# A change to a kernel

A Trainium2 kernel in raw Bass. Each change is traced through the code before it is run; then its result is given, and at the end why.

## The inputs

From the reference program:

~~~python
kernel_name = 'mk_pixart_seq_d4_seqx_r8_5ee1e1'
~~~

The reference program's inputs, by name, type and shape:

~~~text
x: float32 [16, 128, 128]
cond_1024: float32 [16, 128]
ctx_1024: float32 [16, 77, 128]
mask_BxS2_bf1: bool [16, 77]
mask_SxS_bk0: bool [128, 128]
L0_xcond_W_mod: float32 [128, 768]
L0_xcond_b_mod: float32 [768]
L0_xcond_W_qkv: float32 [128, 384]
L0_xcond_b_qkv: float32 [384]
L0_xcond_W_proj: float32 [128, 128]
L0_xcond_b_proj: float32 [128]
L0_xcond_W_qc: float32 [128, 128]
L0_xcond_b_qc: float32 [128]
L0_xcond_W_kvc: float32 [128, 256]
L0_xcond_b_kvc: float32 [256]
L0_xcond_W_cproj: float32 [128, 128]
L0_xcond_b_cproj: float32 [128]
L0_xcond_W_mlp1: float32 [128, 512]
L0_xcond_b_mlp1: float32 [512]
L0_xcond_W_mlp2: float32 [512, 128]
L0_xcond_b_mlp2: float32 [128]
L1_xcond_adaln_w: float32 [128, 768]
L1_xcond_adaln_b: float32 [768]
L1_xcond_qkv_w: float32 [128, 384]
L1_xcond_qkv_b: float32 [384]
L1_xcond_sa_proj_w: float32 [128, 128]
L1_xcond_sa_proj_b: float32 [128]
L1_xcond_q_w: float32 [128, 128]
L1_xcond_q_b: float32 [128]
L1_xcond_kv_w: float32 [128, 256]
L1_xcond_kv_b: float32 [256]
L1_xcond_ca_proj_w: float32 [128, 128]
L1_xcond_ca_proj_b: float32 [128]
L1_xcond_fc1_w: float32 [128, 512]
L1_xcond_fc1_b: float32 [512]
L1_xcond_fc2_w: float32 [512, 128]
L1_xcond_fc2_b: float32 [128]
L2_xcond_ln1_w: float32 [256, 128]
L2_xcond_ln1_b: float32 [256]
L2_xcond_ln2_w: float32 [256, 128]
L2_xcond_ln2_b: float32 [256]
L2_xcond_ln3_w: float32 [256, 128]
L2_xcond_ln3_b: float32 [256]
L2_xcond_qkv_w: float32 [384, 128]
L2_xcond_sa_out_w: float32 [128, 128]
L2_xcond_q_w: float32 [128, 128]
L2_xcond_k_w: float32 [128, 128]
L2_xcond_v_w: float32 [128, 128]
L2_xcond_ca_out_w: float32 [128, 128]
L2_xcond_ffn_w1: float32 [512, 128]
L2_xcond_ffn_b1: float32 [512]
L2_xcond_ffn_w2: float32 [128, 512]
L2_xcond_ffn_b2: float32 [128]
L3_xcond_adaLN_W: float32 [128, 1152]
L3_xcond_adaLN_b: float32 [1152]
L3_xcond_norm1_w: float32 [128]
L3_xcond_qkv_W: float32 [128, 384]
L3_xcond_attn_out_W: float32 [128, 128]
L3_xcond_normc_w: float32 [128]
L3_xcond_cq_W: float32 [128, 128]
L3_xcond_ck_W: float32 [128, 128]
L3_xcond_cv_W: float32 [128, 128]
L3_xcond_co_W: float32 [128, 128]
L3_xcond_norm2_w: float32 [128]
L3_xcond_mlp_W1: float32 [128, 512]
L3_xcond_mlp_b1: float32 [512]
L3_xcond_mlp_W2: float32 [512, 128]
L3_xcond_mlp_b2: float32 [128]
~~~

## The kernel

This version passes the check below. Parts that the changes do not touch are left out, as marked.

~~~python
from contextlib import ExitStack
import numpy as np
import concourse.bass as bass
from concourse import mybir
ALU = mybir.AluOpType
ACT = mybir.ActivationFunctionType
AX = mybir.AxisListType
F32 = mybir.dt.float32
BF16 = mybir.dt.bfloat16
U8 = mybir.dt.uint8
B, N, D = 16, 128, 128
H, HD = 16, 8
C = 77
FF = 512
NC = FF // D
GB = 2
GROUPS = B // GB
TOK = GB * N
HG = 4
NHG = H // HG
PARTS = 3
STACK = (3, 2, 1)
LOADS = 32 * len(STACK)
VT, VW = 6, 32
ONE_AT = 24
TILE_HEADS = [[0, 1, 2], [3, 4, 5], [6, 7, 8], [9, 10, 11], [12, 13], [14, 15]]
OUT_HEADS = [TILE_HEADS[t][k] for k in range(3) for t in range(4)] + [12, 14, 13, 15]
SCALE = float(HD) ** -0.5
BIG = 3.3895313892515355e38
SELF, CROSS, MLP = range(3)
def phase(kind, layer, **more):
    p = dict(kind=kind, layer=layer, mod=None, gate=None, bias=None, qk=None, rope=None, mask=False, eps=0,
             gelu=None)
    p.update(more)
    return p
PHASES = [
# ... lines 37 to 49 left out
NMOD, NGATE, NBIAS, NLAYER, NROPE = 10, 7, 8, 4, 3
NEXT = dict(unit=0, att=0, mlp=0, rope=0, gated=0, cross=0)
for p_ in PHASES:
    p_.update({k + "0": v for k, v in NEXT.items()})
    NEXT["unit"] += GROUPS
    NEXT["att"] += GROUPS * (p_["kind"] != MLP)
    NEXT["mlp"] += GROUPS * (p_["kind"] == MLP)
    NEXT["rope"] += GROUPS * (p_["rope"] is not None)
    NEXT["gated"] += GROUPS * (p_["gate"] is not None)
    NEXT["cross"] += GROUPS * (p_["kind"] == CROSS)
class Unit:
    def __init__(self, p, i, parity):
        self.p, self.i, self.par = p, i, parity
        self.kind, self.layer = p["kind"], p["layer"]
        self.T = N if self.kind == SELF else C
        self.attends = self.kind != MLP
    def n(self, sort="unit"):
        return self.p[sort + "0"] + self.i
    def seq(self, b=0):
        return GB * self.i + b
def static(n):
    if 0 <= n < GROUPS * len(PHASES):
        return Unit(PHASES[n // GROUPS], n % GROUPS, n % 2)
    return None
class Rows:
    def __init__(self, n, i, parity):
        self.number, self.i, self.par = n, i, parity
    def n(self):
        return self.number
    def seq(self, b=0):
        return GB * self.i + b
def alone(unit, n):
    last = n + 3 < GROUPS * len(PHASES)
    unit(*[static(m) for m in (n - 1, n, n + 1, n + 2)], Rows(n + 3, (n + 3) % GROUPS, (n + 3) % 2) if last else None)
def run(eng, unit):
    for k, p in enumerate(PHASES):
        first = GROUPS * k
        if p is PHASES[-1]:
            for n in range(first, first + GROUPS + 1):
                alone(unit, n)
            return
        alone(unit, first)
        alone(unit, first + 1)
        with eng.Fori(1, GROUPS // 2 - 1) as pair:
            for odd in range(2):
                third = pair * 2 + (odd + 3)
                unit(*[Unit(p, pair * 2 + (odd + m), (odd + m) % 2) for m in (-1, 0, 1, 2)],
                     Rows(third + first, third % GROUPS if odd else third, (odd + 3) % 2))
        alone(unit, first + GROUPS - 2)
        alone(unit, first + GROUPS - 1)
VC = VT * VW
WQ, WK, WV, WO, CQ, CK, CV, CO, W1, W2, WEND = np.cumsum([0, D, D, VC, D, D, D, VC, D, FF, FF]).tolist()
def build(nc, x, cond_t, ctx_tok, ctx_t, w, wrot, modw, modb, gatew, gateb, normw, colb, rowb, rowv, mlpb,
          smask, cmask, cmask_t, ident, identb, jmask4, sel, ropec, ropes, out):
    with ExitStack() as ctx:
        def sb(name, shape, dt=F32):
            return ctx.enter_context(nc.sbuf_tensor(name, shape, dt))
        X = sb("X", [N, B, D])
        W = sb("W", [D, NLAYER, WEND])
        WR = sb("WR", [D, NROPE, 2, D])
        SCL = sb("SCL", [D, NMOD, B])
        SHF = sb("SHF", [D, NMOD, B])
        CTXT = sb("CTXT", [D, B * C])
        CTXN = sb("CTXN", [D, B * C])
        COLB = sb("COLB", [D, 8])
        ROWB = sb("ROWB", [N, NBIAS, D])
        ROWV = sb("ROWV", [N, 8, VC])
        MLPB = sb("MLPB", [D, NLAYER, NC])
        ID = sb("ID", [N, N])
        IDB = sb("IDB", [N, N], BF16)
        J4 = sb("J4", [N, HG])
        SEL = sb("SEL", [N, GB * NHG, N], BF16)
        RC = sb("RC", [D, NROPE, 2 * TOK])
        RS = sb("RS", [D, NROPE, 2 * TOK])
        SM = sb("SM", [N, N], BF16)
        CM = sb("CM", [N, B, C], BF16)
        CMT = sb("CMT", [C, B])
        ONE = sb("ONE", [N, N], BF16)
        NHALF = sb("NHALF", [N, B])
        EPS = sb("EPS", [N, len(PHASES) * GROUPS * GB])
        LSC = sb("LSC", [D, len(PHASES), B])
        LSH = sb("LSH", [D, len(PHASES), B])
        XN = sb("XN", [N, GB, D])
        ST = sb("STAT", [N, GB, 6])
        HOLD = sb("HOLD", [N, 1])
        HELD = sb("HELD", [N, 1])
        MV = sb("MV", [N, GB, 2])
        VE = sb("VE", [N, GB])
        RSTD = sb("RSTD", [N, GB])
        XNT = sb("XNT", [D, 2, TOK])
        GATE = sb("GATE", [N, 2, GB, D])
        CG = sb("CG", [D, 2, GB * C])
        CMG = sb("CMG", [N, 2, GB, C], BF16)
        CMTG = sb("CMTG", [C, 2, GB])
        WORK = sb("WORK", [D, 4, 2 * TOK])
        QKT, T1, T2, R1 = [WORK[:, k, :] for k in range(4)]
        PT = sb("PT", [D, PARTS, 2 * TOK], BF16)
        QH = sb("QH", [N, 2, H, TOK], BF16)
        KH = sb("KH", [N, 2, H * TOK], BF16)
        VX = sb("VX", [N, 2, GB, VC])
        VXC = sb("VXC", [N, 2, GB, VC])
        MX = sb("MX", [N, GB * H])
        MHL = sb("MHL", [N, 2, N // 2], BF16)
        MBD = sb("MBD", [N, 2, HG, N], BF16)
        PR = sb("PR", [N, GB, H * N])
        HT = sb("HT", [D, 2, NC, TOK])
        OSA = sb("OSA", [N, GB, 3 * N])
        OSB = sb("OSB", [N // 2, GB, 2 * N])
        RDEN = sb("RDEN", [N, H])
        OQ = sb("OQ", [N, GB, D])
        OT = sb("OT", [D, GB, N])
        YT = sb("YT", [N, 2, GB, D])
        CRAW = PR[:, 0, :].rearrange("p (b d) -> p b d", b=B)
        GATEW = HT[:, :, :, :].rearrange("p u c t -> p (u c t)")[:, 0:NGATE * D]
        G = WORK[0:B, :, :].rearrange("p a t -> p (a t)")[:, 0:2 * NGATE * D].rearrange("p (a c) -> p a c", a=2)
        MODW = sb("MODW", [D, 2, NMOD * D])
        CST = sb("CST", [C, B, 6])
        CMV = sb("CMV", [C, B, 2])
        CVE = sb("CVE", [C, 2, B])
        CS = sb("CS", [D, 2, B])
        CT = sb("CT", [D, 3, B])
        MODB = sb("MODB", [D, 2 * NMOD])
        NORMW = sb("NORMW", [D, 3])
        MU8 = sb("MU8", [N, N + B], U8)
        CM8 = sb("CM8", [1, B * C], U8)
        gate_dram = nc.dram_tensor("gate_rows", (B, NGATE * D), F32, kind="Internal").ap()
        q_dram = nc.dram_tensor("q_parts", (2, PARTS, D, TOK), BF16, kind="Internal").ap()
        ks_dram = nc.dram_tensor("k_parts", (2, PARTS, D, TOK), BF16, kind="Internal").ap()
        kc_dram = nc.dram_tensor("k_context_parts", (2, PARTS, D, GB * C), BF16, kind="Internal").ap()
        SC = ctx.enter_context(nc.psum_tensor("SC", [N, 4, 512], F32))
        POA = ctx.enter_context(nc.psum_tensor("POA", [N, 512], F32))
        POB = ctx.enter_context(nc.psum_tensor("POB", [N, 512], F32))
        TP = ctx.enter_context(nc.psum_tensor("TP", [N, 2, 512], F32))
        TR, PY = TP[:, 0, :], TP[:, 1, :]
        PYOT = PY[:, 2 * D:3 * D]
        PYM = PY[:, 3 * D:3 * D + N // 2].bitcast(BF16)
# ... lines 186 to 191 left out
        names = ("cond_in mods_in gatew_in small_in modb_in rows_in ctx_in ctxt_in const_in wrot_in gate_out gate_in out_done "
# ... lines 193 to 195 left out
                 "qk_psum v_psum rope_parts rotated part1 rest1 part2 part3 parts_out qk_in v_ready "
                 "s_psum mx_ready neg_hi neg_ready m_psum mbd_ready st_psum p_ready o_psum oa_ready ob_ready "
                 "tr_psum rden_ready oq_ready ot_psum ot_ready y_psum yt_ready gated x_ready h_psum h_ready").split()
        S = {k: ctx.enter_context(nc.semaphore("s_" + k)) for k in names}
        x_in = [ctx.enter_context(nc.semaphore(f"s_x_in{i}")) for i in range(4)]
        w_in = [ctx.enter_context(nc.semaphore(f"s_w_in{i}")) for i in range(NLAYER)]
        block = ctx.enter_context(nc.Block())
        NCONST, NSMALL = 6, 5
        per_bank = 512 // C
        CBANKS = [(lo, min(lo + per_bank, B)) for lo in range(0, B, per_bank)]
        def wait(eng, name, value):
            if not isinstance(value, int) or value > 0:
                eng.wait_ge(S[name], value)
        def wl(layer, at, width=D):
            return W[:, layer, at:at + width]
        def weights(u):
            return (WQ, WK, WV, WO) if u.kind == SELF else (CQ, CK, CV, CO)
        def width(u):
            return TOK + GB * u.T
        def k_dram(u):
            return ks_dram if u.kind == SELF else kc_dram
        @block.sync
        def _(sp):
# ... lines 219 to 229 left out
            sp.wait_ge(S["kh_zero"], 1)
            def ahead(*values):
                return [v if isinstance(v, int) else sp.to_reg(v) for v in values]
            def stack(u):
                a = u.n("att")
                loaded, split, left, used = ahead(LOADS * a, a + 1, 32 * (a + 1), 4 * (a - 1))
                wait(sp, "qk_in", loaded)
                wait(sp, "part3", split)
# ... lines 238 to 250 left out
            def gates(u):
                if u.p["gate"] is not None:
                    used, last = ahead(u.n() - 1 + GROUPS, 16 * u.n("gated"))
                    wait(sp, "x_ready", used)
                    wait(sp, "gate_in", last)
                    at = u.p["gate"] * D
                    sp.dma_start(GATE[:, u.par, :, :],
                                 gate_dram[bass.ds(u.seq(), GB), at:at + D].partition_broadcast(N))\
                      .then_inc(S["gate_in"], 16)
            def unit(prev, u, nxt, nxt2, rows):
                if nxt2 and nxt2.attends:
                    stack(nxt2)
                if nxt:
                    gates(nxt)
                if prev and prev.p is PHASES[-1]:
                    wait(sp, "x_ready", *ahead(prev.n() + 1 + GROUPS))
                    sp.dma_start(out[bass.ds(prev.seq(), GB)].rearrange("b t d -> t b d"),
                                 X[:, bass.ds(prev.seq(), GB), :]).then_inc(S["out_done"], 16)
# ... lines 269 to 278 left out
        def _(act):
# ... lines 280 to 300 left out
            def normed(u):
                wait(act, "xnt_psum", u.n() + 1)
                for b in range(GB):
                    row = bass.ds(GB * u.n() + b, 1)
                    act.activation(XNT[:, u.par, b * N:b * N + N], TR[:, b * N:b * N + N], ACT.Identity,
                                   bias=shifts[:, row], scale=scales[:, row]).then_inc(S["xnt_ready"], 1)
            def first_part(u):
                a, end = u.n("att"), width(u)
                wait(act, "parts_out", 32 * a)
                if u.p["rope"] is not None:
                    wait(act, "rotated", u.n("rope") + 1)
                    act.activation(PT[:, 0, 0:end], QKT[:, 0:end], ACT.Copy).then_inc(S["part1"], 1)
# ... lines 313 to 321 left out
            def second_part(u):
                a, end = u.n("att"), width(u)
                wait(act, "rest1", a + 1)
                act.activation(PT[:, 1, 0:end], R1[:, 0:end], ACT.Copy).then_inc(S["part2"], 1)
            def transposed(u, b):
                wait(act, "ot_psum", 2 * u.n("att") + b + 1)
                act.activation(OT[:, b, :], PYOT, ACT.Copy).then_inc(S["ot_ready"], 1)
            def probabilities(u, k):
                b, pr = divmod(k, 2)
                more = {}
                if u.p["mask"] and u.kind == CROSS:
                    more = dict(bias=CMTG[:, u.par, b:b + 1])
                wait(act, "st_psum", 4 * u.n("att") + k + 1)
                act.activation(PR[0:u.T, b, pr * 1024:pr * 1024 + 1024], SC[0:u.T, 2:4, :],
                               ACT.Exp, **more).then_inc(S["p_ready"], 1)
            def outputs(u, b):
                wait(act, "o_psum", 2 * u.n("att") + b + 1)
                act.activation(OSA[:, b, :], POA[:, 0:3 * N], ACT.Copy).then_inc(S["oa_ready"], 1)
            def hidden(u):
                f = ACT.Gelu if u.p["gelu"] == "erf" else ACT.Gelu_apprx_tanh
                for c in range(NC):
                    wait(act, "h_psum", NC * u.n("mlp") + c + 1)
                    act.activation(HT[:, u.par, c, :], SC[:, c, 0:TOK], f,
                                   bias=MLPB[:, u.layer, c:c + 1]).then_inc(S["h_ready"], 1)
            def unit(prev, u, nxt, nxt2, rows):
                late = prev and prev.attends
                now = u and u.attends
                soon = nxt and nxt.attends
                lone = nxt and not soon and now
                ahead = nxt2 and nxt2.attends
                if now:
                    if u.p["mask"] and u.kind == CROSS:
                        wait(act, "cm_ready", 2 * (u.i + 1))
                    probabilities(u, 0)
                if ahead:
                    first_part(nxt2)
                turned = ahead and nxt2.p["rope"] is not None
                if late and not turned:
                    transposed(prev, 0)
                if now:
                    probabilities(u, 1)
                if ahead:
                    second_part(nxt2)
                if late and turned:
                    transposed(prev, 0)
                if now:
                    probabilities(u, 2)
                if late:
                    transposed(prev, 1)
                if now:
                    outputs(u, 0)
                    probabilities(u, 3)
                if rows and not lone:
                    if nxt and not soon:
                        hidden(nxt)
                    normed(rows)
                if now:
                    outputs(u, 1)
                if lone or not rows:
                    if nxt and not soon:
                        hidden(nxt)
                    if rows:
# ... lines 384 to 390 left out
            for k, (lo, hi) in enumerate(CBANKS):
                act.wait_ge(S["ct_psum"], k + 1)
                act.activation(CTXN[:, C * lo:C * hi], SC[:, k, 0:C * (hi - lo)], ACT.Copy).then_inc(S["ct_ready"], 1)
            alone(unit, -1)
            run(act, unit)
        @block.gpsimd
        def _(pool):
            def hold():
                return pool.tensor_tensor(HELD[:, :], NHALF[:, 0:1], NHALF[:, 0:1], ALU.mult)
# ... lines 400 to 419 left out
            def moments(u):
                n = u.n()
                wait(pool, "ln_moments", n + 1)
                pool.tensor_tensor(VE[:, :], MV[:, :, 1], EPS[:, bass.ds(n * GB, GB)], ALU.add).then_inc(S["var_eps"], 1)
                wait(pool, "var_eps", n + 1)
                pool.tensor_tensor(RSTD[:, :], VE[:, :], NHALF[:, 0:GB], ALU.pow).then_inc(S["rstd_ready"], 1)
            def context(u):
                wait(pool, "v_psum", u.n("att"))
                hold()
                src = CTXN if u.layer == 0 else CTXT
                pool.tensor_copy(CG[:, u.par, :], src[:, bass.ds(C * u.seq(), GB * C)]).then_inc(S["cg_ready"], 1)
            def third_part(u):
                a, end = u.n("att"), width(u)
                wait(pool, "part2", a + 1)
                pool.tensor_tensor(PT[:, 2, 0:end], R1[:, 0:end], PT[:, 1, 0:end], ALU.subtract)\
                    .then_inc(S["part3"], 1)
            def masks(u):
                wait(pool, "p_ready", 4 * (u.n("att") - 1))
                hold()
                pool.tensor_copy(CMG[:, u.par, :, :], CM[:, bass.ds(u.seq(), GB), :]).then_inc(S["cm_ready"], 1)
                pool.tensor_copy(CMTG[:, u.par, :], CMT[:, bass.ds(u.seq(), GB)]).then_inc(S["cm_ready"], 1)
            def add(u):
                mine = bass.ds(u.seq(), GB)
                wait(pool, "yt_ready", u.n() + 1)
                if u.p["gate"] is not None:
                    wait(pool, "gate_in", 16 * (u.n("gated") + 1))
                    pool.tensor_tensor(YT[:, u.par, :, :], YT[:, u.par, :, :], GATE[:, u.par, :, :], ALU.mult)\
                        .then_inc(S["gated"], 1)
                    wait(pool, "gated", u.n("gated") + 1)
                pool.tensor_tensor(X[:, mine, :], X[:, mine, :], YT[:, u.par, :, :], ALU.add).then_inc(S["x_ready"], 1)
            def unit(prev, u, nxt, nxt2, rows):
                if nxt and nxt.kind == CROSS and nxt.p["mask"]:
                    masks(nxt)
                if rows:
                    moments(rows)
                if nxt2 and nxt2.attends:
                    third_part(nxt2)
                if nxt2 and nxt2.kind == CROSS:
                    context(nxt2)
                if prev:
                    add(prev)
# ... lines 461 to 481 left out
        def _(dve):
# ... lines 483 to 513 left out
            for n, p in enumerate(PHASES):
                if p["mod"] is not None:
                    if n and PHASES[n - 1]["mod"] is not None:
                        runs[-1][2] += 1
                    else:
# ... lines 519 to 522 left out
            def stats(u):
                n = u.n()
                wait(dve, "x_ready", n + 1)
                for b in range(GB):
                    ins = dve.bn_stats(ST[:, b, :], X[:, bass.ds(u.seq(b), 1), :])
                ins.then_inc(S["ln_stats"], 1)
                wait(dve, "ln_stats", n + 1)
                dve.tensor_copy(HOLD[:, :], ST[:, 0, 0:1])
                for b in range(GB):
                    ins = dve.bn_aggr(MV[:, b, :], ST[:, b, :])
                ins.then_inc(S["ln_moments"], 1)
            def normalise(u):
                n = u.n()
                wait(dve, "rstd_ready", n + 1)
                wait(dve, "xnt_psum", n)
                for b in range(GB):
                    ins = dve.tensor_scalar(XN[:, b, :], X[:, bass.ds(u.seq(b), 1), :], MV[:, b, 0:1],
                                            RSTD[:, b:b + 1], ALU.subtract, ALU.mult)
                ins.then_inc(S["xn_ready"], 1)
            def residual(u):
                n = u.n()
                wait(dve, "y_psum", n + 1)
                wait(dve, "x_ready", n - 1 + GROUPS)
                y = PY[:, 0:GB * D].rearrange("p (b d) -> p b d", b=GB)
                if u.p["bias"] is None:
                    dve.tensor_copy(YT[:, u.par, :, :], y).then_inc(S["yt_ready"], 1)
                else:
                    row = ROWB[:, u.p["bias"]:u.p["bias"] + 1, :].to_broadcast([N, GB, D])
                    dve.tensor_tensor(YT[:, u.par, :, :], y, row, ALU.add).then_inc(S["yt_ready"], 1)
            def v_tiles(u):
                a = u.n("att")
                wait(dve, "v_psum", a + 1)
                dst = VX if u.kind == SELF else VXC
                k = u.p["att0"] // GROUPS
                dve.tensor_tensor(dst[0:u.T, u.par, :, :], POA[0:u.T, 0:GB * VC].rearrange("p (b c) -> p b c", b=GB),
                                  ROWV[0:u.T, k:k + 1, :].to_broadcast([u.T, GB, VC]), ALU.add)\
                   .then_inc(S["v_ready"], 1)
            def rotate(u):
                a, end, r = u.n("att"), width(u), u.p["rope"]
                wait(dve, "qk_psum", a + 1)
                dve.tensor_tensor(T1[:, 0:end], POB[:, 0:end], RC[:, r, 0:end], ALU.mult)\
                   .then_inc(S["rope_parts"], 1)
                dve.tensor_tensor(T2[:, 0:end], TR[:, 0:end], RS[:, r, 0:end], ALU.mult)\
                   .then_inc(S["rope_parts"], 1)
                wait(dve, "rope_parts", 2 * (u.n("rope") + 1))
                dve.tensor_tensor(QKT[:, 0:end], T1[:, 0:end], T2[:, 0:end], ALU.add).then_inc(S["rotated"], 1)
            def rest(u):
                a, end = u.n("att"), width(u)
                wait(dve, "part1", a + 1)
                wait(dve, "part3", a)
                if u.p["qk"] is None:
                    src = POB if u.p["rope"] is None else QKT
                    dve.tensor_tensor(R1[:, 0:end], src[:, 0:end], PT[:, 0, 0:end], ALU.subtract)\
                       .then_inc(S["rest1"], 1)
                    return
                for k, (lo, hi) in enumerate(((0, TOK), (TOK, end))):
                    c = u.p["qk"] + k
                    last = dve.scalar_tensor_tensor(out=R1[:, lo:hi], in0=POB[:, lo:hi], scalar=COLB[:, c:c + 1],
                                                    in1=PT[:, 0, lo:hi], op0=ALU.add, op1=ALU.subtract)
                last.then_inc(S["rest1"], 1)
            def maxima(u, k):
                wait(dve, "s_psum", 4 * u.n("att") + k + 1)
                bank = SC[:, 0:2, 0:HG * u.T].rearrange("p g (h k) -> p g h k", h=HG)
                dve.tensor_reduce(MX[:, 8 * k:8 * k + 8].rearrange("p (g h) -> p g h", g=2), bank, AX.X, ALU.max)\
                   .then_inc(S["mx_ready"], 1)
            def divide(u, b):
                k = 2 * u.n("att") + b
                wait(dve, "tr_psum", k + 1)
                dve.reciprocal(RDEN[:, :], sums).then_inc(S["rden_ready"], 1)
                wait(dve, "rden_ready", k + 1)
                dve.tensor_tensor(OQ[:, b, 0:96].rearrange("p (i t d) -> p i t d", i=3, t=4), own_a,
                                  RDEN[:, 0:12].rearrange("p (i t) -> p i t", i=3).unsqueeze(3)
                                  .to_broadcast([N, 3, 4, HD]), ALU.mult)
                dve.tensor_tensor(OQ[:, b, 96:128].rearrange("p (i t d) -> p i t d", i=2, t=2), own_b,
                                  RDEN[:, 12:16].rearrange("p (i t) -> p i t", i=2).unsqueeze(3)
                                  .to_broadcast([N, 2, 2, HD]), ALU.mult).then_inc(S["oq_ready"], 1)
            def outputs(u, b):
                wait(dve, "o_psum", 2 * u.n("att") + b + 1)
                dve.tensor_copy(OSB[:, b, :], POB[0:N // 2, 0:2 * N]).then_inc(S["ob_ready"], 1)
            def negated(u):
                a = u.n("att")
                wait(dve, "mx_ready", 4 * (a + 1))
                dve.tensor_scalar(MHL[:, 0, 0:GB * H], MX[:, :], -1.0, None, ALU.mult).then_inc(S["neg_hi"], 1)
                wait(dve, "neg_hi", a + 1)
                dve.scalar_tensor_tensor(out=MHL[:, 1, 0:GB * H], in0=MX[:, :], scalar=-1.0, in1=MHL[:, 0, 0:GB * H],
                                         op0=ALU.mult, op1=ALU.subtract).then_inc(S["neg_ready"], 1)
            def spread(u):
                a = u.n("att")
                wait(dve, "m_psum", a + 1)
                dve.tensor_tensor(MBD[:, u.par, :, :], PYM.unsqueeze(1).to_broadcast([N, HG, N]),
                                  J4[:, :].unsqueeze(2).to_broadcast([N, HG, N]), ALU.mult).then_inc(S["mbd_ready"], 1)
            def unit(prev, u, nxt, nxt2, rows):
                late = prev and prev.attends
                now = u and u.attends
                soon = nxt and nxt.attends
                ahead = nxt2 and nxt2.attends
                if rows:
                    stats(rows)
                if soon:
                    v_tiles(nxt)
                turned = ahead and nxt2.p["rope"] is not None
                if turned:
                    rotate(nxt2)
                if late and not turned:
                    divide(prev, 0)
                if soon:
                    maxima(nxt, 0)
                if ahead:
                    rest(nxt2)
                if late:
                    divide(prev, 0 if turned else 1)
                if rows:
                    normalise(rows)
                if soon:
                    maxima(nxt, 1)
                if late and turned:
                    divide(prev, 1)
                if now:
                    outputs(u, 0)
                if soon:
                    maxima(nxt, 2)
                if prev:
                    residual(prev)
                if soon:
                    maxima(nxt, 3)
                    negated(nxt)
                if now:
                    outputs(u, 1)
                if soon:
                    spread(nxt)
            alone(unit, -3)
            dve.wait_ge(S["gatew_in"], 32)
            for k, (lo, hi) in enumerate(((0, 4 * D), (4 * D, NGATE * D))):
                dve.wait_ge(S["g_psum"], k + 1)
                dve.tensor_tensor(G[:, 1, lo:hi], (POA, POB)[k][0:B, 0:hi - lo], G[:, 0, lo:hi], ALU.add)\
                   .then_inc(S["g_ready"], 1)
            dve.wait_ge(S["small_in"], 16 * NSMALL)
            dve.wait_ge(S["const_set"], 5)
            for dst, src in ((SM[:, :], MU8[:, 0:N]), (CMT[:, :], MU8[0:C, N:N + B]),
                             (CM[0:1, :, :], CM8[:, :].rearrange("p (b c) -> p b c", b=B))):
                dve.tensor_scalar(dst, src, -1.0, BIG, ALU.add, ALU.mult).then_inc(S["mask_ready"], 1)
            for k in (0, 2, 4, 6):
                dve.tensor_scalar(COLB[:, k:k + 1], COLB[:, k:k + 1], SCALE, None, ALU.mult).then_inc(S["mask_ready"], 1)
            dve.wait_ge(S["const_in"], 16 * NCONST)
            dve.wait_ge(S["rows_in"], 32)
            dve.wait_ge(S["const_set"], 9)
            dve.wait_ge(S["gate_out"], 16)
            alone(unit, -2)
            dve.wait_ge(S["cmoments"], 1)
            dve.wait_ge(S["crstd"], 1)
            for b in range(B):
                last = dve.tensor_scalar(CRAW[0:C, b, :], CRAW[0:C, b, :], CMV[:, b, 0:1], CVE[:, 1, b:b + 1],
                                         ALU.subtract, ALU.mult)
            last.then_inc(S["cn_ready"], 1)
            alone(unit, -1)
            run(dve, unit)
        @block.tensor
        def _(pe):
            def mm(o, l, r, start=True, stop=True, **more):
                return pe.matmul(o, l, r, start=start, stop=stop, **more)
            pe.wait_ge(S["cond_ready"], 1)
            for part in range(2):
                pe.wait_ge(S["mods_in"], 32)
                if part:
                    pe.wait_ge(S["mod_step"], 1)
                for k in range(NMOD):
                    at = part * 256 + k * B
                    last = mm(PY[:, at:at + B], MODW[:, part, k * D:k * D + D], CS[:, 0 if k < 4 else 1, :])
                last.then_inc(S["mod_psum"], 1)
            pe.wait_ge(S["gatew_in"], 32)
            mm(POA[0:B, 0:4 * D], CS[:, 0, :], GATEW[:, 0:4 * D]).then_inc(S["g_psum"], 1)
            mm(POB[0:B, 0:3 * D], CS[:, 1, :], GATEW[:, 4 * D:7 * D]).then_inc(S["g_psum"], 1)
            pe.wait_ge(S["const_in"], 16 * NCONST)
            def normed(u):
                wait(pe, "xnt_ready", GB * u.n())
                wait(pe, "xn_ready", u.n() + 1)
                for b in range(GB):
                    last = pe.transpose(TR[:, b * N:b * N + N], XN[:, b, :], ID[:, :])
                last.then_inc(S["xnt_psum"], 1)
            def source(u):
                return XNT[:, u.par, :] if u.kind == SELF else CG[:, u.par, :]
            def project_v(u):
                wait(pe, "oa_ready", 2 * (u.n("att") - 1))
                if u.kind == CROSS:
                    wait(pe, "cg_ready", u.n("cross") + 1)
                for b in range(GB):
                    last = mm(POA[0:u.T, b * VC:b * VC + VC], source(u)[:, b * u.T:b * u.T + u.T],
                              wl(u.layer, weights(u)[2], VC))
                last.then_inc(S["v_psum"], 1)
            def project_qk(u):
                wq, wk = [wl(u.layer, k) for k in weights(u)[:2]]
                x, end = XNT[:, u.par, :], width(u)
                src = x
                if u.kind == CROSS:
                    src = (CTXN if u.layer == 0 else CTXT)[:, bass.ds(C * u.seq(), GB * C)]
                wait(pe, "xnt_ready", GB * (u.n() + 1))
                wait(pe, "ob_ready", 2 * (u.n("att") - 2))
                if isinstance(u.i, int) and u.i == 0:
                    layer = u.layer
                    pe.wait_ge(w_in[layer], 16)
                    pe.wait_ge(S["wq_scaled"], 2 * layer + 2 if layer < 2 else 2 * NLAYER + NROPE)
                    if u.kind == CROSS:
                        pe.wait_ge(S["ctxt_in"], 16)
                last = mm(POB[:, 0:TOK], wq, x)
                last = mm(POB[:, TOK:end], wk, src)
                if u.p["rope"] is not None:
                    mm(TR[:, 0:TOK], WR[:, u.p["rope"], 0, :], x)
                    last = mm(TR[:, TOK:end], WR[:, u.p["rope"], 1, :], src)
                last.then_inc(S["qk_psum"], 1)
            def keys(u, h, b):
                k = KH[:, u.par, 0:H * GB * u.T].rearrange("p (h t) -> p h t", h=H)
                return k[:, h, b * u.T:b * u.T + u.T]
            def scores(u, k):
                b, a = k // 2, u.n("att")
                if k == 0:
                    wait(pe, "qk_in", LOADS * (a + 1))
                    if u.p["mask"] and u.kind == CROSS:
                        wait(pe, "cm_ready", 2 * (u.i + 1))
                wait(pe, "mx_ready", 4 * a + k)
                masked = u.p["mask"]
                for bank in range(2):
                    g = 2 * (k % 2) + bank
                    whole = SC[:, bank, 0:HG * u.T].rearrange("p (h k) -> p h k", h=HG)
                    if masked and u.kind == SELF:
                        mm(whole, IDB[:, :], SM[:, :].unsqueeze(1).to_broadcast([N, HG, N]), stop=False,
                           skip_group_check=True)
                    elif masked:
                        mm(whole, ONE[:, :], CMG[:, u.par, b:b + 1, :].to_broadcast([N, HG, C]), stop=False,
                           skip_group_check=True)
                    for j in range(HG):
                        last = mm(whole[:, j, :], QH[:, u.par, HG * g + j, b * N:b * N + N], keys(u, HG * g + j, b),
                                  start=not masked, skip_group_check=masked)
                last.then_inc(S["s_psum"], 1)
            def shifted(u, k):
                b, pr = divmod(k, 2)
                a = u.n("att")
                wait(pe, "p_ready", 4 * a + k)
                masked = u.p["mask"] and u.kind == SELF
                for bank in range(2):
                    g = 2 * pr + bank
                    dst = SC[0:u.T, 2 + bank, :].rearrange("p (h q) -> p h q", h=HG)
                    if masked:
                        mm(dst, SM[:, :], IDB[:, :].unsqueeze(1).to_broadcast([N, HG, N]), stop=False,
                           skip_group_check=True)
                    else:
                        mm(dst, SEL[:, NHG * b + g, 0:u.T], MBD[:, u.par, :, :], stop=False, skip_group_check=True)
                    for j in range(HG):
                        last = mm(dst[:, j, :], keys(u, HG * g + j, b), QH[:, u.par, HG * g + j, b * N:b * N + N],
                                  start=False, stop=not masked, skip_group_check=True)
                    if masked:
                        last = mm(dst, SEL[:, NHG * b + g, 0:u.T], MBD[:, u.par, :, :], start=False, skip_group_check=True)
                last.then_inc(S["st_psum"], 1)
            def values(u, b):
                wait(pe, "p_ready", 4 * u.n("att") + 2 * b + 2)
                v = (VX if u.kind == SELF else VXC)[:, u.par, b, :]
                for t, heads in enumerate(TILE_HEADS):
                    bank, row = (POA, t) if t < 4 else (POB, t - 4)
                    n = len(heads) * N
                    last = mm(bank[VW * row:VW * row + VW, 0:n], v[:, VW * t:VW * t + VW],
                              PR[:, b, heads[0] * N:heads[0] * N + n])
                last.then_inc(S["o_psum"], 1)
            def to_rows(u, b):
                k = 2 * u.n("att") + b
                wait(pe, "oa_ready", k + 1)
                wait(pe, "ob_ready", k + 1)
                for i in range(3):
                    pe.transpose(TR[:, i * N:i * N + N], OSA[:, b, i * N:i * N + N], ID[:, :])
                for i in range(2):
                    at = 3 * N + i * N // 2
                    last = pe.transpose(TR[:, at:at + N // 2], OSB[:, b, i * N:i * N + N], ID[0:N // 2, 0:N // 2])
                last.then_inc(S["tr_psum"], 1)
            def to_features(u, b):
                wait(pe, "oq_ready", 2 * u.n("att") + b + 1)
                pe.transpose(PYOT, OQ[:, b, :], ID[:, :]).then_inc(S["ot_psum"], 1)
            def project_out(u, b):
                wait(pe, "ot_ready", 2 * u.n("att") + b + 1)
                last = mm(PY[:, b * D:b * D + D], OT[:, b, :], wl(u.layer, weights(u)[3]))
                if b == GB - 1:
                    last.then_inc(S["y_psum"], 1)
            def hidden(u, chunks):
                for c in chunks:
                    wait(pe, "h_ready", NC * (u.n("mlp") - 1) + c + 1)
                    mm(SC[:, c, 0:TOK], wl(u.layer, W1 + c * D), XNT[:, u.par, :]).then_inc(S["h_psum"], 1)
            def mlp_out(u):
                wait(pe, "h_ready", NC * (u.n("mlp") + 1))
                wait(pe, "yt_ready", u.n())
                for b in range(GB):
                    for c in range(NC):
                        last = mm(PY[:, b * D:b * D + D], HT[:, u.par, c, b * N:b * N + N], wl(u.layer, W2 + c * D),
                                  start=c == 0, stop=c == NC - 1)
                last.then_inc(S["y_psum"], 1)
            def unit(prev, u, nxt, nxt2, rows):
                late = prev and prev.attends
                now = u and u.attends
                soon = nxt and nxt.attends
                ahead = nxt2 and nxt2.attends
                turned = ahead and nxt2.p["rope"] is not None
                if ahead:
                    project_qk(nxt2)
                if now:
                    wait(pe, "mbd_ready", u.n("att") + 1)
                    shifted(u, 0)
                if nxt and not soon and not now:
                    wait(pe, "xnt_ready", GB * (nxt.n() + 1))
                    hidden(nxt, range(NC))
                if late:
                    if nxt2:
                        wait(pe, "xnt_ready", GB * (nxt2.n() + 1))
                    if not turned:
                        to_rows(prev, 0)
                if soon:
                    if u and not now:
                        wait(pe, "h_ready", NC * (u.n("mlp") + 1))
                    scores(nxt, 0)
                if late and not turned:
                    wait(pe, "yt_ready", prev.n())
                    to_features(prev, 0)
                if now:
                    shifted(u, 1)
                if late and turned:
                    wait(pe, "rope_parts", 2 * (nxt2.n("rope") + 1))
                    to_rows(prev, 0)
                if late and not turned:
                    project_out(prev, 0)
                    to_rows(prev, 1)
                if soon:
                    scores(nxt, 1)
                if late and turned:
                    wait(pe, "yt_ready", prev.n())
                    to_features(prev, 0)
                if now:
                    shifted(u, 2)
                if late and turned:
                    project_out(prev, 0)
                    to_rows(prev, 1)
                if now:
                    if soon:
                        wait(pe, "v_ready", nxt.n("att") + 1)
                    if ahead:
                        wait(pe, "rest1", nxt2.n("att") + 1)
                    values(u, 0)
                if late:
                    to_features(prev, 1)
                if soon:
                    scores(nxt, 2)
                if now:
                    shifted(u, 3)
                if late:
                    project_out(prev, 1)
                if u and not now:
                    mlp_out(u)
                lone = nxt and not soon and now
                if rows and not lone:
                    if ahead and not late:
                        wait(pe, "rest1", nxt2.n("att") + 1)
                    normed(rows)
                if soon:
                    scores(nxt, 3)
                if now:
                    wait(pe, "oa_ready", 2 * u.n("att") + 1)
                    wait(pe, "ob_ready", 2 * u.n("att") + 1)
                    values(u, 1)
                if soon:
                    wait(pe, "neg_ready", nxt.n("att") + 1)
                    pe.transpose(PYM, MHL[:, :, :].rearrange("p a c -> p (a c)"), IDB[:, :]).then_inc(S["m_psum"], 1)
                if ahead:
                    project_v(nxt2)
                if lone:
                    wait(pe, "xnt_ready", GB * (nxt.n() + 1))
                    hidden(nxt, range(NC))
                    if rows:
                        normed(rows)
            alone(unit, -3)
            pe.wait_ge(S["mod_step"], 3)
            pe.wait_ge(S["g_ready"], 2)
            pe.wait_ge(S["const_set"], 9)
            alone(unit, -2)
            pe.wait_ge(S["cn_ready"], 1)
            for k, (lo, hi) in enumerate(CBANKS):
                for b in range(lo, hi):
                    last = pe.transpose(SC[:, k, C * (b - lo):C * (b - lo + 1)], CRAW[0:C, b, :], ID[0:C, 0:C])
                last.then_inc(S["ct_psum"], 1)
            pe.wait_ge(S["ct_ready"], len(CBANKS))
            alone(unit, -1)
            run(pe, unit)
def kernel(**inputs):
    import ml_dtypes
    import concourse.bacc as bacc
    from concourse.bass_utils import run_bass_kernel_spmd
    t = {k: np.asarray(v) for k, v in inputs.items()}
    L = [{k[9:]: v for k, v in t.items() if k.startswith(f"L{n}_xcond_")} for n in range(4)]
    a, b, c, d = L
    def cut(m, n):
        return m[..., n * D:(n + 1) * D]
    by_width = np.arange(D).reshape(H, HD).T.reshape(-1)
    swap = np.arange(D).reshape(H, 2, HD // 2)[:, ::-1].reshape(-1)[by_width]
    outs = np.concatenate([np.arange(h * HD, h * HD + HD) for h in OUT_HEADS])
    def tiles(m, one=0.0):
        r = np.zeros(m.shape[:-1] + (VT, VW), m.dtype)
        for k, heads in enumerate(TILE_HEADS):
            r[..., k, 0:HD * len(heads)] = m[..., heads[0] * HD:(heads[-1] + 1) * HD]
        r[..., ONE_AT] = one
        return r.reshape(m.shape[:-1] + (VC,))
    def blocks(wt):
        return np.concatenate([wt[k * D:k * D + D] for k in range(NC)], axis=1)
    def layer(q, k, v, o, cq, ck, cv, co, w1, w2):
        return np.concatenate([q[:, by_width], k[:, by_width], tiles(v), o[outs], cq[:, by_width], ck[:, by_width],
                               tiles(cv), co[outs], w1, blocks(w2)], axis=1)
    qkv2 = c["qkv_w"].T
    w = np.stack([
        layer(*[cut(a["W_qkv"], n) for n in range(3)], a["W_proj"], a["W_qc"], cut(a["W_kvc"], 0), cut(a["W_kvc"], 1),
              a["W_cproj"], a["W_mlp1"], a["W_mlp2"]),
        layer(*[cut(b["qkv_w"], n) for n in range(3)], b["sa_proj_w"], b["q_w"], cut(b["kv_w"], 0), cut(b["kv_w"], 1),
              b["ca_proj_w"], b["fc1_w"], b["fc2_w"]),
        layer(*[cut(qkv2, n) for n in range(3)], c["sa_out_w"].T, c["q_w"].T, c["k_w"].T, c["v_w"].T,
              c["ca_out_w"].T, c["ffn_w1"].T, c["ffn_w2"].T),
        layer(*[cut(d["qkv_W"], n) for n in range(3)], d["attn_out_W"], d["cq_W"], d["ck_W"], d["cv_W"],
# ... lines 940 to 961 left out
    rowv = np.stack([tiles(m, 1.0) for m in (cut(a["b_qkv"], 2), cut(a["b_kvc"], 1), cut(b["qkv_b"], 2),
                                             cut(b["kv_b"], 1))] + [tiles(np.zeros(D, np.float32), 1.0)] * 4)
    mlpb = np.stack([x.reshape(NC, D).T for x in (a["b_mlp1"], b["fc1_b"], c["ffn_b1"], d["mlp_b1"])], axis=1)
    row = np.arange(N)
    jmask4 = (row[:, None] % HG == np.arange(HG)).astype(np.float32)
    sel = np.repeat((row[:, None] % (N // 2) // HG == np.arange(GB * NHG))[:, :, None], N, axis=2)\
        .astype(ml_dtypes.bfloat16)
    half = HD // 2
# ... lines 970 to 973 left out
    pos[0] = np.tile(tok, 2 * GB)
    pos[1, :TOK] = np.tile(tok, GB)
    pos[1, TOK:TOK + GB * C] = np.tile(np.arange(C), GB)
    pos[2] = np.tile(tok % (N // 2), 2 * GB)
# ... lines 978 to 990 left out
    args = {k[3:]: nc.dram_tensor(k, v.shape, mybir.dt.from_np(v.dtype), kind="ExternalInput").ap()
            for k, v in arrays.items()}
    out = nc.dram_tensor("out", (B, N, D), F32, kind="ExternalOutput").ap()
# ... lines 994 to 997 left out
~~~

## The check

Each version is built for the chip and then run in the instruction-level simulator with its race detector on. The run must end, and the outputs must be finite and agree with the reference within bounds. A version can fail by a data race, a semaphore race, a deadlock, NaN or inf, wrong values, a read of memory that it has not written, or a refusal by the build. The simulator fills memory that was never written with NaN and refuses most reads of bytes that still belong to an earlier tile.

## Change 1, to the kernel above

~~~diff
--- before.py
+++ after.py
@@ -580,9 +580,10 @@
                     last = dve.scalar_tensor_tensor(out=R1[:, lo:hi], in0=POB[:, lo:hi], scalar=COLB[:, c:c + 1],
                                                     in1=PT[:, 0, lo:hi], op0=ALU.add, op1=ALU.subtract)
                 last.then_inc(S["rest1"], 1)
-            def maxima(u, k):
+            def maxima(u, k, wide):
                 wait(dve, "s_psum", 4 * u.n("att") + k + 1)
-                bank = SC[:, 0:2, 0:HG * u.T].rearrange("p g (h k) -> p g h k", h=HG)
+                first = 2 * (wide and k % 2)
+                bank = SC[:, first:first + 2, 0:HG * u.T].rearrange("p g (h k) -> p g h k", h=HG)
                 dve.tensor_reduce(MX[:, 8 * k:8 * k + 8].rearrange("p (g h) -> p g h", g=2), bank, AX.X, ALU.max)\
                    .then_inc(S["mx_ready"], 1)
             def divide(u, b):
@@ -625,26 +626,31 @@
                     rotate(nxt2)
                 if late and not turned:
                     divide(prev, 0)
+                inside = not now and not late
+                if prev and inside:
+                    residual(prev)
+                if ahead and not now:
+                    rest(nxt2)
                 if soon:
-                    maxima(nxt, 0)
-                if ahead:
+                    maxima(nxt, 0, not now)
+                if ahead and now:
                     rest(nxt2)
                 if late:
                     divide(prev, 0 if turned else 1)
                 if rows:
                     normalise(rows)
                 if soon:
-                    maxima(nxt, 1)
+                    maxima(nxt, 1, not now)
                 if late and turned:
                     divide(prev, 1)
                 if now:
                     outputs(u, 0)
                 if soon:
-                    maxima(nxt, 2)
-                if prev:
+                    maxima(nxt, 2, not now)
+                if prev and not inside:
                     residual(prev)
                 if soon:
-                    maxima(nxt, 3)
+                    maxima(nxt, 3, not now)
                     negated(nxt)
                 if now:
                     outputs(u, 1)
@@ -732,17 +738,17 @@
             def keys(u, h, b):
                 k = KH[:, u.par, 0:H * GB * u.T].rearrange("p (h t) -> p h t", h=H)
                 return k[:, h, b * u.T:b * u.T + u.T]
-            def scores(u, k):
+            def scores(u, k, wide):
                 b, a = k // 2, u.n("att")
                 if k == 0:
                     wait(pe, "qk_in", LOADS * (a + 1))
                     if u.p["mask"] and u.kind == CROSS:
                         wait(pe, "cm_ready", 2 * (u.i + 1))
-                wait(pe, "mx_ready", 4 * a + k)
+                wait(pe, "mx_ready", 4 * a + k - (wide and k > 0))
                 masked = u.p["mask"]
                 for bank in range(2):
                     g = 2 * (k % 2) + bank
-                    whole = SC[:, bank, 0:HG * u.T].rearrange("p (h k) -> p h k", h=HG)
+                    whole = SC[:, 2 * (wide and k % 2) + bank, 0:HG * u.T].rearrange("p (h k) -> p h k", h=HG)
                     if masked and u.kind == SELF:
                         mm(whole, IDB[:, :], SM[:, :].unsqueeze(1).to_broadcast([N, HG, N]), stop=False,
                            skip_group_check=True)
@@ -830,10 +836,10 @@
                         wait(pe, "xnt_ready", GB * (nxt2.n() + 1))
                     if not turned:
                         to_rows(prev, 0)
+                if u and not now and soon:
+                    mlp_out(u)
                 if soon:
-                    if u and not now:
-                        wait(pe, "h_ready", NC * (u.n("mlp") + 1))
-                    scores(nxt, 0)
+                    scores(nxt, 0, not now)
                 if late and not turned:
                     wait(pe, "yt_ready", prev.n())
                     to_features(prev, 0)
@@ -846,7 +852,7 @@
                     project_out(prev, 0)
                     to_rows(prev, 1)
                 if soon:
-                    scores(nxt, 1)
+                    scores(nxt, 1, not now)
                 if late and turned:
                     wait(pe, "yt_ready", prev.n())
                     to_features(prev, 0)
@@ -864,12 +870,12 @@
                 if late:
                     to_features(prev, 1)
                 if soon:
-                    scores(nxt, 2)
+                    scores(nxt, 2, not now)
                 if now:
                     shifted(u, 3)
                 if late:
                     project_out(prev, 1)
-                if u and not now:
+                if u and not now and not soon:
                     mlp_out(u)
                 lone = nxt and not soon and now
                 if rows and not lone:
@@ -877,7 +883,7 @@
                         wait(pe, "rest1", nxt2.n("att") + 1)
                     normed(rows)
                 if soon:
-                    scores(nxt, 3)
+                    scores(nxt, 3, not now)
                 if now:
                     wait(pe, "oa_ready", 2 * u.n("att") + 1)
                     wait(pe, "ob_ready", 2 * u.n("att") + 1)
~~~

### Trace

**Step 1. The diff, hunk by hunk.**
- `maxima(u, k, wide)`: reads SC banks `first:first+2`, where `first = 2 * (wide and k % 2)`. It waits on `s_psum` and increments `mx_ready`.
- DVE `unit`: `residual(prev)` moves before the maxima when `inside`. `rest(nxt2)` moves before `maxima(nxt, 0)` when `not now`. The maxima calls get `wide = not now`.
- `scores(u, k, wide)`: the `mx_ready` wait is lowered by one when wide and `k > 0`. Odd k goes to SC banks 2 and 3 when wide.
- PE `unit`: for `u and not now and soon`, `mlp_out(u)` moves ahead of `scores(nxt, 0)`, and the separate `h_ready` wait is removed. The other MLP units keep the late position.
- The remaining hunks pass `not now` to scores 1, 2 and 3.

**Step 2. When is wide true?** It needs `soon` with u absent or an MLP unit. GROUPS is 8, so this is n = -1 (nxt = unit 0) and each u = MLP7 whose nxt starts an attention phase. Both calls go through `alone`, never through a Fori body. DVE and PE compute the same `not now`, so they agree on banks.
`now` may be None, but `not now` is a bool, so `first` is 0 or 2 and bank indices stay within 0..3. When not wide the wait becomes `4 * a + k - False`, which equals the old value; in a loop this subtracts a Python bool from an expression. A bool is an int in Python, and the code already subtracts ints from such expressions. A small builder risk remains.

**Step 3. SC handoff, with 4a = M.**
- scores 0 waits M and writes banks 0,1.
- scores 1 waits M+1-1 = M and writes banks 2,3.
- scores 2 waits M+1, so maxima 0 has finished reading banks 0,1.
- scores 3 waits M+2, so maxima 1 has finished reading banks 2,3.
- maxima k waits `s_psum` M+k+1 and reads the pair that scores k wrote.

Can PE and DVE meet in one bank? While maxima 1 reads 2,3, PE can only write 0,1 (scores 2). While maxima 2 reads 0,1, PE can only write 2,3 (scores 3). The Trainium skill's PSUM page asks for guards by bank and quadrant, and these waits give them.

**Step 4. Who used banks 2,3 before and after?** Before, at MLP7: ACT `hidden(u)` reads `SC[:, c, 0:TOK]`, c = 0..3. The removed wait was `h_ready` NC*(mlp+1). `mlp_out(u)` begins with `wait(pe, "h_ready", NC * (u.n("mlp") + 1))`, on the same queue ahead of scores 0, so all four banks are free.
Before, at n = -1: the context transposes use banks 0..2 (16 rows at 6 per bank), and `pe.wait_ge(S["ct_ready"], len(CBANKS))` covers their reads.
After: `shifted(u, 0)` writes banks 2 and 3 in the next unit. It is preceded by `mbd_ready` >= att+1, and spread follows `negated`, whose wait is `mx_ready` 4(a+1). Maxima 3 is therefore complete. The next unit's narrow scores 0 waits for 4a of its own count, also all four maxima.

**Step 5. Does early mlp_out deadlock?** At n = MLP7, `mlp_out` waits `yt_ready` >= u.n, which is `residual(prev)` with prev = MLP6. At its former place after `maxima(nxt, 2)`, that residual would have waited for scores behind mlp_out. Here prev is MLP, so `late` is false and `inside` is true: residual comes before every maxima.
Residual needs `y_psum` prev.n+1, from `mlp_out(MLP6)` in PE's preceding unit, and `x_ready` prev.n-1+8, from add(MLP5) or an older one, in Pool's earlier unit. DVE steps ahead of it are stats(rows), v_tiles(nxt) and perhaps rotate(nxt2). v_tiles needs `project_v(nxt)` at the end of PE's previous unit. rotate needs `project_qk(nxt2)`, first in this PE unit. None of them sits behind mlp_out. The circle is open.

**Step 6. rest(nxt2) before maxima(nxt, 0).** It waits `part1` a+1 and `part3` a. ACT's `first_part(nxt2)` waits `parts_out` 32a and, for rope, `rotated`; the non-rope branch and most of SP's stack are left out. The printed SP lines depend on part3 and previous loads, plus a count `used` of 4*(a-1), whose semaphore is not printed. Could that count need maxima(nxt)? For nxt it covers units up to two earlier, and ACT needs only nxt's stores before handling nxt2. `part3` for nxt came from Pool's preceding unit. No printed line makes part1 wait for maxima(nxt).
PE issues project_qk(nxt2) first, and its `xnt_ready` comes from the previous ACT unit. Its POB write follows the earlier `rest1` wait (`if ahead and not late`) before normed. At n = -2 and MLP6 the order residual, rest, normalise has the same suppliers.

**Step 7. normed(rows) inside the wide sequence.** PE runs scores 0,1,2, then the `rest1` wait, then normed on `xn_ready`, then scores 3. DVE runs rest, maxima 0, normalise, maxima 1, 2, 3. Scores 2 needs only maxima 0. normalise needs `xnt_psum` rows.n from the previous normed, and Pool's rstd, issued at the front of its unit. Every wait is supplied earlier in order.

**Step 8. PY bank.** mlp_out(MLP7) writes PY columns 0..255 after `yt_ready` shows residual(MLP6) has read them. Next, the PYM transpose writes columns 384..447 after `neg_ready`. Its start clears written-bits, not data, and mlp_out's accumulation groups are already finished. `residual(MLP7)` runs in the next DVE unit, after `spread`, which waited `m_psum`; no later PE write to PY can run before it, since the next PYM waits `neg_ready` and prev is not late there. No overlap.

**Step 9. Middle MLP units and the tail.** At u = MLP3, DVE does stats, residual(MLP2), normalise. residual writes `YT[par]`; add of the unit two back finished through `x_ready`. Pool's add(prev) may now overlap normalise(rows), but it writes X rows of group n-1 while normalise reads group n+3, four apart modulo 8. MV is rewritten only by the next stats on the DVE queue, and RSTD only after it, with Pool waiting `ln_moments`. At u = MLP0 prev is CROSS7, `late` holds, and the old order stays. At the final n, prev is the last MLP unit; its residual needs y_psum already issued, and rows, nxt and nxt2 are None.

**Step 10. Legality and values.** maxima reads one PSUM tensor, two adjacent banks, the old shape. Each score matmul stays within one bank. MX slots by k are unchanged, so values match. Masked groups in banks 2,3 carry `skip_group_check`; unmasked ones start and stop per head.

**Step 11. Forecast.** No fault was found. The riskiest new access is the scores 1 write into banks 2,3 without waiting for maxima 0; it is closed by the `h_ready` wait in `mlp_out`, and by the `mx_ready` 4a+2 wait for its successor. Residual risk lies in the unprinted parts of first_part and stack. The version is expected to pass.

Verdict before the run: it passes the check (chance of passing: 88 in 100).

### Result

The version passed the check.

## Why change 1 passed

A near version deadlocked:

~~~text
DeadlockException: Deadlock detected!
simulate(): machine quiescent with 42 timeline(s) still parked — deadlock:
  core 0 I-11269: parked on SemWait { wait: SyncWait { sync_type: semaphore, id: 171, ant_name: Some("s_yt_ready"), wait_mode: sem_ge_imm, wait_value: Some(23), wait_reg: None }, receive_overhead_ns: 29 }
  core 0 I-1903: parked on SemWait { wait: SyncWait { sync_type: semaphore, id: 139, ant_name: Some("s_xnt_psum"), wait_mode: sem_ge_imm, wait_value: Some(27), wait_reg: None }, receive_overhead_ns: 8 }
[cut]
~~~

From that version to this one:

~~~diff
--- before.py
+++ after.py
@@ -627,4 +627,7 @@
                 if late and not turned:
                     divide(prev, 0)
+                inside = not now and not late
+                if prev and inside:
+                    residual(prev)
                 if ahead and not now:
                     rest(nxt2)
@@ -645,5 +648,5 @@
                 if soon:
                     maxima(nxt, 2, not now)
-                if prev:
+                if prev and not inside:
                     residual(prev)
                 if soon:
~~~

The riskiest place is the moved `mlp_out(u)` at the end of an MLP phase. On PE it now precedes `scores(nxt, 0)`, and it holds `wait(pe, "yt_ready", u.n())`, a count supplied by `residual(prev)` on DVE. For u = 23 and prev = 22 the wait is 23, exactly the parked `s_yt_ready` value. Pool's `add(prev)` for unit 22 waits for the same count, so the printed line may be either wait; both need `residual(prev)` for unit 22.

In the near version `residual(prev)` stood after `maxima(nxt, 2, not now)`. DVE then needed `s_psum` from scores that sat behind `mlp_out(23)` on PE: a circle. The `s_xnt_psum` 27 wait fits ACT's `normed(rows)` for n = 26, downstream of the stalled PE. DVE's own parked wait is in the cut part, so its place at `maxima(nxt, 0, not now)` is likely, not shown.

Here `inside = not now and not late` is true at u = 23, and `if prev and inside: residual(prev)` precedes every maxima. Its `y_psum` 23 comes from `mlp_out(22)` in PE's preceding unit, so the circle is open.

The wider SC use is also ordered. Removing the separate `h_ready` wait is safe because `mlp_out` holds the same one. The lowered `mx_ready` waits still protect each bank pair. The rule, from the code: with in-order queues, a wait's producer must not stand behind work that needs instructions after that wait.

The trace in hindsight. The forecast was right. Step 5 decided it and named the very circle that the near version fell into; steps 3 and 4 closed the bank reuse. Step 6 has one false detail: "At n = -2 and MLP6 the order residual, rest, normalise". At n = -2 prev is `static(-3)`, which is None, so no residual runs there; the order holds at MLP6. The slip does not affect the verdict. The result settles step 2's doubt about subtracting a Python bool in the `mx_ready` value, for this build. It also shows that the left-out parts of `first_part` and `stack`, on which step 6 partly rested, close no circle in the simulated run. Chip timing: not run.

To carry over. When a block with a wait is moved earlier on one engine's queue, find the producer of that wait on the other engine and check that nothing ahead of the producer needs work queued behind the moved block, especially at phase boundaries.
